# A change to a kernel

A Trainium2 kernel in raw Bass. Each change is traced through the code before it is run; then its result is given, and at the end why.

## The inputs

The reference program's inputs, by name, type and shape:

~~~text
x: float32 [32, 56, 256]
ctx_2048: float32 [32, 1500, 256]
mask_BxS2_ik0: int32 [32, 1500]
g_xattn: float32 [1]
g_ffn: float32 [1]
L0_xattn_Wq: float32 [256, 256]
L0_xattn_bq: float32 [256]
L0_xattn_Wk: float32 [256, 256]
L0_xattn_bk: float32 [256]
L0_xattn_Wv: float32 [256, 256]
L0_xattn_bv: float32 [256]
L0_xattn_Wo: float32 [256, 256]
L0_xattn_bo: float32 [256]
L0_xattn_ln_gamma: float32 [256]
L0_xattn_ln_beta: float32 [256]
L0_xattn_residual_scale: float32 []
L0_ffn_w_router: float32 [256, 8]
L0_ffn_w_fc: float32 [8, 256, 256]
L0_ffn_w_proj: float32 [8, 256, 256]
~~~

## The kernel

This version passes the check below. Parts that the changes do not touch are left out, as marked.

~~~python
import concourse.bass as bass
from concourse import mybir
from contextlib import ExitStack
B, S, D, T = 32, 56, 256, 1500
NH, HD = 16, 16
P = 128
KD = D // P
TC = 125
GC = 4
TG = TC * GC
NG = T // TG
NC = NG * GC
TOK = B * S
NT = TOK // P
NP = B // 2
PW = 2 * S
PG = 2 * NG
PC = 2 * NC
RT = 12
ST = 4
HS = NH // ST
HW = HS * HD
NE = 8
FT = 256
NF = TOK // FT
VW = HD + 1
PB = 6
# ... lines 28 to 34 stand in the diff
BIG = 3.0e38
# ... lines 36 to 42 stand in the diff
    AX = mybir.AxisListType
    with ExitStack() as ctx:
        def sem(name):
            return ctx.enter_context(nc.semaphore(name))
        def sb(name, shape, dt=fp32, scope=ctx):
            return scope.enter_context(nc.sbuf_tensor(name, shape, dt))
        def plain(ap):
            return ap.bitcast(fp32)
        def wait(eng, s, value):
            if not isinstance(value, int) or value > 0:
                eng.wait_ge(s, value)
        def step(f, e):
            return f * NE + e if isinstance(f, int) else None
        yT_hi = sb("yT_hi", [P, KD, TOK], fp32r)
        yT_lo = sb("yT_lo", [P, KD, TOK], fp32r)
        we_hi = sb("we_hi", [P, NW, KD, D], fp32r)
        we_lo = sb("we_lo", [P, NW, KD, D], fp32r)
        w_raw = sb("w_raw", [P, KD, D])
        wo = sb("wo", [P, KD, D])
# ... lines 62 to 68 stand in the diff
        tg = sb("tg", [P, 2])
        rs = sb("rs", [P, 1])
        held = [sb(f"held_{i}", [P, 1]) for i in range(3)]
        xq = sb("xq", [P, D])
        xn = sb("xn", [P, D])
        xr = sb("xr", [P, D])
# ... lines 75 to 84 stand in the diff
        var_e = [sb(f"var_e_{i}", [P, 1]) for i in range(3)]
        rstd = [sb(f"rstd_{i}", [P, 1]) for i in range(3)]
        att = ExitStack()
        wk_hi = sb("wk_hi", [P, KD, D], fp32r, scope=att)
# ... lines 89 to 129 left out
        ffn.close()
        sc_ps = ctx.enter_context(nc.psum_tensor("sc_ps", [P, 4, 512], fp32))
# ... lines 132 to 140 stand in the diff
        mask_in = sem("mask_in")
        wk_in = sem("wk_in")
# ... lines 143 to 161 left out
        k_lo = sem("k_lo")
# ... lines 163 to 165 left out
        scores_done = sem("scores_done")
        exp_done = sem("exp_done")
# ... lines 168 to 175 stand in the diff
        xT_done = sem("xT_done")
        qp_done = sem("qp_done")
# ... lines 178 to 185 stand in the diff
        op_done = sem("op_done")
        dlt_evac = sem("dlt_evac")
# ... lines 188 to 191 left out
        yt_done = sem("yt_done")
        yhi_done = sem("yhi_done")
        ylo_done = sem("ylo_done")
# ... lines 195 to 203 left out
        acc_in = [sem(f"acc_in{i}") for i in range(3)]
# ... lines 205 to 217 left out
        def _(sp):
            sp.dma_start(raw[:, 0, :, :], a["ctxT"][0]).then_inc(raw_in[0], 16)
            sp.dma_start(cst[:, :], a["cst"]).then_inc(cst_in, 16)
            sp.dma_start(wv[:, :, :], a["wv"]).then_inc(wv_in, 16)
            sp.dma_start(mask_i[0:TC, :], a["mask"]).then_inc(mask_in, 16)
            sp.dma_start(raw[:, 1, :, :], a["ctxT"][1]).then_inc(raw_in[1], 16)
            sp.dma_start(wr[:, :, :], a["wr"]).then_inc(wr_split, 16)
            sp.dma_start(wo[:, :, :], a["wo"]).then_inc(wo_in, 16)
# ... lines 226 to 247 stand in the diff
                    .then_inc(acc_in[part], 16)
                if part == 0:
                    pack(NP - 1)
            for f in range(NF):
                sp.wait_ge(acc_done, 2 * NE * (f + 1))
                sp.dma_start(out[:, 2 * f:2 * f + 2, :], acc[:, 2 * f:2 * f + 2, :]).then_inc(out_done, 16)
            sp.wait_ge(out_done, 16 * NF)
        @block.gpsimd
        def _(pool):
# ... lines 257 to 259 left out
            def inv_std(ln, i):
                pool.wait_ge(var_done[ln], i + 1)
                pool.tensor_tensor(rstd[ln][0:PW, :], var_e[ln][0:PW, :], mhalf[0:PW, :], ALU.pow)\
                    .then_inc(rstd_done[ln], 1)
            def x_plus_beta(i):
                pool.wait_ge(xr_in, 16 * i + 16)
                pool.tensor_tensor(xr[0:PW, :], xr[0:PW, :], bet[0:PW, :], ALU.add).then_inc(xb_done, 1)
            def expert_lo(i):
# ... lines 268 to 277 stand in the diff
                    inv_std(2, i - 1)
# ... lines 279 to 287 stand in the diff
                    at = step(f, e)
# ... lines 289 to 301 stand in the diff
            def mm3(ps, w_h, w_l, m_h, m_l, first, last):
                pe.matmul(ps, w_h, m_h, start=first, stop=False)
                pe.matmul(ps, w_h, m_l, start=False, stop=False)
                return pe.matmul(ps, w_l, m_h, start=False, stop=last)
            def k_proj(n, m, s, side=None):
# ... lines 307 to 312 left out
                for k in range(KD):
                    last = mm3(k_ps[:, m, 0:TG], wk_hi[:, k, ws], wk_lo[:, k, ws], c_hi[:, s, k, :], c_lo[:, s, k, :],
                               k == 0, k == KD - 1)
                last.then_inc(kproj_done, 1)
            def v_proj(n, half, s):
# ... lines 318 to 320 left out
                for j in range(2):
                    cs = slice((2 * half + j) * TC, (2 * half + j + 1) * TC)
                    for k in range(KD):
                        last = mm3(v_bank[0:TC, j * D:(j + 1) * D], c_hi[:, s, k, cs], c_lo[:, s, k, cs],
                                   wv_hi[:, k, :], wv_lo[:, k, :], k == 0, k == KD - 1)
                last.then_inc(vproj_done, 1)
# ... lines 327 to 337 stand in the diff
                else:
                    pe.wait_ge(kpart_done, 2 * (n - 1) + half + 1)
                    pe.wait_ge(vpart_done, 2 * (n - 1) + half + 1)
                k_rows = slice(part * HW, (part + 1) * HW)
# ... lines 342 to 362 left out
            def scores(i, c):
# ... lines 364 to 371 left out
                for m in range(KD):
                    for term, (k, q) in enumerate(((kh, q_hi), (kh, q_lo), (kl, q_hi))):
                        for r in range(2):
                            rows = slice(r * HW, (r + 1) * HW)
                            last = pe.matmul(sc_ps[0:TC, 2 * (c % 2) + r, m * HS * S:(m + 1) * HS * S],
                                             k[rows, g % 2, m, cs], q[rows, b, m, :, :], start=term == 0, stop=term == 2)
                last.then_inc(scores_done, 1)
            def pv(i, c):
# ... lines 380 to 385 left out
                for h in range(NH):
                    col, q = divmod(h, ST)
                    at = (h // HS % 2 * KD + h // (2 * HS)) * HS + h % HS
                    last = pe.matmul(o_ps[q * 32:q * 32 + VW, col * S:(col + 1) * S], vst[0:TC, c // GC % 2, c % GC, h, :],
# ... lines 390 to 420 stand in the diff
                both = logit_ps[part][:, t * 2 * NE:(t + 1) * 2 * NE]
                pe.matmul(both, yT_hi[:, 0, ts], wr_2[:, 0, :, :], start=True, stop=False, skip_group_check=True)
                for k in range(KD):
# ... lines 424 to 435 stand in the diff
                    more = not (final and q == PG - 1)
                    if first and q == 1:
                        pe.wait_ge(o_clear, 1)
# ... lines 439 to 446 stand in the diff
                    if first and q == 0:
                        pe.wait_ge(v_evac, 2)
                    scores(i, c + 1)
                    if not more:
                        pe.wait_ge(ylo_done, NP - 1)
                        pe.wait_ge(wr_split, 18)
                        pe.wait_ge(k_lo, KD * B * NG)
                        for t in range(RT):
# ... lines 455 to 475 stand in the diff
            x_transpose(0, first_side)
            pe.wait_ge(wq_in, 16)
            q_proj(0, first_side)
            pe.wait_ge(wlo_done, 1)
            k_proj(0, 0, 0)
            k_proj(0, 1, 0)
# ... lines 482 to 493 stand in the diff
                for m in range(KD):
                    ws = slice(m * P, (m + 1) * P)
                    for k in range(KD):
                        last = mm3(sc_ps[:, e % 2, m * FT:(m + 1) * FT], we_hi[:, 2 * e, k, ws], we_lo[:, 2 * e, k, ws],
                                   yT_hi[:, k, bass.ds(f * FT, FT)], yT_lo[:, k, bass.ds(f * FT, FT)], k == 0, k == KD - 1)
                last.then_inc(fc_done, 1)
            def proj(f, e):
# ... lines 501 to 503 left out
                for t in range(2):
                    ts = slice(t * P, (t + 1) * P)
                    for k in range(KD):
                        last = mm3(sc_ps[:, 2 + e % 2, t * D:(t + 1) * D], h_hi[:, e % NB, k, ts], h_lo[:, e % NB, k, ts],
                                   we_hi[:, 2 * e + 1, k, :], we_lo[:, 2 * e + 1, k, :], k == 0, k == KD - 1)
                last.then_inc(y2_done, 1)
            def experts(f, first=False):
                for e in range(NE):
# ... lines 512 to 529 stand in the diff
            pe.wait_ge(welo_done, NW)
            pe.wait_ge(exp_done, B * NC - 1)
            fc(0, 0)
            for d in range(GC, 0, -1):
# ... lines 534 to 540 stand in the diff
        @block.scalar
        def _(act):
# ... lines 543 to 547 left out
            def ctx_high(n, s, count):
# ... lines 549 to 551 left out
                act.activation(c_hi[:, s, :, :], raw[:, s, :, :], ACT.Copy).then_inc(ctx_hi, 1)
            def exps(i, c):
                n = i * PC + c
                act.wait_ge(scores_done, n + 1)
                wait(act, pv_done, n - PB + 1)
# ... lines 557 to 575 stand in the diff
                act.dma_start(w_raw[:, :, :], a["we"][bass.ds(i, 1)].squeeze(0)).then_inc(wraw_in, 16)
            def expert_hi(i):
                act.wait_ge(wraw_in, 16 * i + 16)
                act.activation(we_hi[:, bass.ds(i, 1), :, :].squeeze(1), w_raw[:, :, :], ACT.Copy).then_inc(wehi_done, 1)
            def load_xq(i):
                wait(act, xn_done, i)
                act.dma_start(xq[0:PW, :], a["x"][bass.ds(i * PW, PW), :]).then_inc(xq_in, 16)
            def load_xr(i):
                wait(act, x1_done, i)
                act.dma_start(xr[0:PW, :], a["x"][bass.ds(i * PW, PW), :]).then_inc(xr_in, 16)
            def store_x1(i):
                act.wait_ge(x1_done, i + 1)
                act.dma_start(x1_dram[bass.ds(i * PW, PW), :], x1[0:PW, :]).then_inc(x1_out, 16)
            def second_of_two(part):
# ... lines 590 to 600 stand in the diff
                        load_xr(i)
                        if not final:
# ... lines 603 to 615 stand in the diff
                        k_hi_evac(i * PG + q + 1, half, (q + 1) % 2)
                    if half == 0:
                        exps(i, 2 * u + 1)
                    if u == 1:
                        expert_hi(i)
                    if u == 11 and final:
                        second_of_two(0)
# ... lines 623 to 636 left out
            for m in range(KD):
# ... lines 638 to 646 stand in the diff
                    at = step(f, e)
                    act.wait_ge(fc_done, u + 1)
                    if not (first and e < 2):
                        act.wait_ge(sq_done, u - 1)
                    act.activation(h_relu[:, e % 2, :, :], sc_ps[:, e % 2, :].rearrange("p (m n) -> p m n", m=KD),
                                   ACT.Relu).then_inc(relu_done, 1)
                    act.wait_ge(sq_done, u + 1)
# ... lines 654 to 670 stand in the diff
        def _(dve):
# ... lines 672 to 676 left out
            def statistics(ln, i, src):
                dve.bn_stats(st6[ln][0:PW, :], src[0:PW, :]).then_inc(ln_step[ln], 1)
                dve.wait_ge(ln_step[ln], 2 * i + 1)
                dve.memset(held[ln][:, :], 0.0)
                dve.bn_aggr(mv[ln][0:PW, :], st6[ln][0:PW, :]).then_inc(ln_step[ln], 1)
                dve.wait_ge(ln_step[ln], 2 * i + 2)
# ... lines 683 to 688 stand in the diff
                dve.wait_ge(k_hi, KD * n + m + 1)
                dve.scalar_tensor_tensor(kl[:, s, m, :], k_ps[:, m, 0:TG], bk[:, m:m + 1], plain(kh[:, s, m, :]),
                                         ALU.add, ALU.subtract).then_inc(k_lo, 1)
# ... lines 692 to 695 left out
            def v_evac_step(n, half, s):
                v_bank = first_v[half] if isinstance(n, int) and n == 0 else v_ps
                dve.wait_ge(vproj_done, 2 * n + half + 1)
                wait(dve, pv_done, (n - 2) * GC + 2 * half + 2)
                shape = [TC, 2, NH, HD]
                dve.tensor_tensor(vst[0:TC, s, 2 * half:2 * half + 2, :, 0:HD],
# ... lines 702 to 709 stand in the diff
            def q_split(i, b):
                n = 2 * i + b
                src = qT[:, :, b * S:(b + 1) * S]
                dve.wait_ge(qT_done, i + 1)
                wait(dve, q_ready, 2 * n)
                dve.tensor_copy(q_rnd[:, :, :], src).then_inc(q_step, 1)
                dve.wait_ge(q_step, 2 * n + 1)
                dve.tensor_tensor(q_rem[:, :, :], src, plain(q_rnd[:, :, :]), ALU.subtract).then_inc(q_step, 1)
            def q_high(i, b):
                n = 2 * i + b
                dve.wait_ge(q_step, 2 * n + 2)
                wait(dve, scores_done, NC * (n - 1))
                q_diagonal(q_hi, b, plain(q_rnd[:, :, :]))
            def q_low(i, b):
                dve.wait_ge(q_step, 2 * (2 * i + b) + 2)
                q_diagonal(q_lo, b, q_rem[:, :, :])
            def q_diagonal(dst, b, part):
                shape = [P, KD, HS, S]
                dve.tensor_tensor(dst[:, b, :, :, :], part.unsqueeze(2).to_broadcast(shape),
                                  hmask[:, :].unsqueeze(1).unsqueeze(3).to_broadcast(shape), ALU.mult).then_inc(q_ready, 1)
            def o_evac_step(i, b):
                dve.wait_ge(pv_done, NC * (2 * i + b + 1))
                if b == 0:
# ... lines 733 to 755 stand in the diff
                statistics(1, i, dlt)
            def x_after(i):
                normalised(1, i, dlt, dlt).then_inc(x1_step, 1)
                dve.wait_ge(x1_step, 2 * i + 1)
                dve.tensor_tensor(dlt[0:PW, :], dlt[0:PW, :], gam[0:PW, :], ALU.mult).then_inc(x1_step, 1)
                dve.wait_ge(x1_step, 2 * i + 2)
                dve.wait_ge(xb_done, i + 1)
                wait(dve, x1_out, 16 * i)
                dve.tensor_tensor(x1[0:PW, :], dlt[0:PW, :], xr[0:PW, :], ALU.add).then_inc(x1_done, 1)
            def x_after_statistics(i):
                dve.wait_ge(x1_done, i + 1)
# ... lines 767 to 773 stand in the diff
                shape = [P, t1 - t0, NE]
                revs = rev_e[:, :].unsqueeze(1).to_broadcast(shape)
                return t0, t1, revs, (lambda b: b[:, t0:t1].unsqueeze(2).to_broadcast(shape))
            def route_largest(part, top, pick):
# ... lines 778 to 804 left out
            def clip(i, c):
# ... lines 806 to 873 stand in the diff
            dve.wait_ge(xq_in, 16)
            statistics(0, 0, xq)
            normalised(0, 0, xn, xq).then_inc(xn_done, 1)
# ... lines 877 to 883 left out
            q_split(0, 0)
            q_high(0, 0)
            q_low(0, 0)
            dve.wait_ge(mask_in, 16)
# ... lines 888 to 894 stand in the diff
                v_evac_step(0, half, 0)
            dve.memset(o_ps[:, :], 0.0).then_inc(o_clear, 1)
            dve.memset(held[0][:, :], 0.0).then_inc(ylo_done, 1)
# ... lines 898 to 906 left out
            dve.wait_ge(wr_split, 17)
# ... lines 908 to 916 stand in the diff
                for t in range(2):
# ... lines 918 to 923 left out
            def experts(f, first=False):
                for e in range(NE):
                    u = f * NE + e
                    dve.wait_ge(relu_done, u + 1)
                    if not (first and e < 2):
                        dve.wait_ge(hlo_done, u - 1)
                    r = h_relu[:, e % 2, :, :]
                    dve.tensor_tensor(h_sq[:, e % 2, :, :], r, r, ALU.mult).then_inc(sq_done, 1)
                    if e >= 2:
                        accumulate(f, e - 2)
                    elif not first:
                        accumulate(f - 1, NE - 2 + e)
                    beside_experts(step(f, e))
            def beside_experts(at):
# ... lines 938 to 972 stand in the diff
def kernel(x, ctx_2048, mask_BxS2_ik0, g_xattn, g_ffn, L0_xattn_Wq, L0_xattn_bq, L0_xattn_Wk, L0_xattn_bk,
           L0_xattn_Wv, L0_xattn_bv, L0_xattn_Wo, L0_xattn_bo, L0_xattn_ln_gamma, L0_xattn_ln_beta,
           L0_xattn_residual_scale, L0_ffn_w_router, L0_ffn_w_fc, L0_ffn_w_proj):
    import numpy as np
# ... lines 977 to 985 left out
    wo = np.ascontiguousarray(np.asarray(L0_xattn_Wo).T.reshape(KD, 2, ST, HD, D).transpose(2, 1, 3, 0, 4))
    r = np.arange(P)
    arrays = {
# ... lines 989 to 991 left out
        "wk": rows(np.asarray(L0_xattn_Wk).T), "wv": rows(np.asarray(L0_xattn_Wv).T), "wq": rows(np.asarray(L0_xattn_Wq).T),
        "wo": wo.reshape(P, KD, D), "wr": rows(L0_ffn_w_router),
        "we": np.ascontiguousarray(np.stack([rows(L0_ffn_w_fc), rows(L0_ffn_w_proj)], 1).reshape(NW, P, KD, D)),
        "rows": np.concatenate([row(v) for v in (L0_xattn_bv, L0_xattn_bo, L0_xattn_ln_gamma, L0_xattn_ln_beta,
# ... lines 996 to 1002 stand in the diff
    }
    nc = bacc.Bacc("TRN2", target_bir_lowering=False, num_devices=1)
    args = {k: nc.dram_tensor(f"in_{k}", v.shape, mybir.dt.from_np(v.dtype), kind="ExternalInput").ap()
# ... lines 1006 to 1012 stand in the diff
~~~

## The check

Each version is built for the chip and then run in the instruction-level simulator with its race detector on. The run must end, and the outputs must be finite and agree with the reference within bounds. A version can fail by a data race, a semaphore race, a deadlock, NaN or inf, wrong values, a read of memory that it has not written, or a refusal by the build. The simulator fills memory that was never written with NaN and refuses most reads of bytes that still belong to an earlier tile.

## Change 1, to the kernel above

~~~diff
--- before.py
+++ after.py
@@ -28,7 +28,7 @@
 UN = PC // 2
 NW = 2 * NE
 NB = 4
-CST = (P, P, NE, HS, KD, KD)
+CST = (P, NE, HS, KD, KD)
 EPS = 1e-5
 EXP_HI = 5.184705528587072e21
 EXP_LO = 1.9287498479639178e-22
@@ -36,7 +36,7 @@
 FAR = 1.0e30
 SCALE = HD ** -0.5
 RES_SCALE_MAX = 0.3
-def gated_cross_attention_moe(nc, a, x1_dram, out):
+def gated_cross_attention_moe(nc, a, x1_dram, sums_dram, inv_dram, out):
     fp32, fp32r, i32 = mybir.dt.float32, mybir.dt.float32r, mybir.dt.int32
     ALU = mybir.AluOpType
     ACT = mybir.ActivationFunctionType
@@ -62,7 +62,7 @@
         wr = sb("wr", [P, KD, NE])
         wr_2 = sb("wr_2", [P, KD, 2, NE], fp32r)
         cst = sb("cst", [P, sum(CST)])
-        ident, sumsel, rev_e, hmask, bk, bq = (cst[:, sum(CST[:i]):sum(CST[:i + 1])] for i in range(len(CST)))
+        ident, rev_e, hmask, bk, bq = (cst[:, sum(CST[:i]):sum(CST[:i + 1])] for i in range(len(CST)))
         rowv = sb("rowv", [P, 4 * D + 3])
         bv, bo, gam, bet = (rowv[:, i * D:(i + 1) * D] for i in range(4))
         gates = rowv[:, 4 * D:4 * D + 3]
@@ -75,10 +75,8 @@
         dlt = sb("dlt", [P, D])
         x1 = sb("x1", [P, D])
         ctxo = sb("ctxo", [P, ST, PW])
-        sum_hi = sb("sum_hi", [P, ST, PW], fp32r)
-        sum_lo = sb("sum_lo", [P, ST, PW], fp32r)
-        sumsel_r = sb("sumsel_r", [P, P], fp32r)
         rec = sb("rec", [P, ST, PW])
+        sums = sb("sums", [ST * ST * PW // HD, HD])
         mhalf = sb("mhalf", [P, 1])
         st6 = [sb(f"st6_{i}", [P, 6]) for i in range(3)]
         mv = [sb(f"mv_{i}", [P, 2]) for i in range(3)]
@@ -132,9 +130,9 @@
         k_ps = ctx.enter_context(nc.psum_tensor("k_ps", [P, KD, 512], fp32))
         v_ps = ctx.enter_context(nc.psum_tensor("v_ps", [P, 512], fp32))
         o_ps = ctx.enter_context(nc.psum_tensor("o_ps", [P, 512], fp32))
-        side_ps = k_ps[:, 0, :]
-        logit_ps = [k_ps[:, 1, :], o_ps[:, :]]
-        first_side = sc_ps[:, 0, :]
+        side_ps = [k_ps[:, 1, 0:KD * PW], k_ps[:, 1, KD * PW:512]]
+        logit_ps = [k_ps[:, 0, :], o_ps[:, :]]
+        first_side = sc_ps[:, 0, 0:KD * PW]
         first_v = [v_ps[:, :], sc_ps[:, 3, :]]
         cst_in = sem("cst_in")
         row_in = sem("row_in")
@@ -168,8 +166,6 @@
         clip_done = sem("clip_done")
         pv_done = sem("pv_done")
         o_evac = sem("o_evac")
-        sum_split = sem("sum_split")
-        sel_done = sem("sel_done")
         xq_in = sem("xq_in")
         xn_done = sem("xn_done")
         xt_done = sem("xt_done")
@@ -178,8 +174,10 @@
         qT_done = sem("qT_done")
         xr_in = sem("xr_in")
         xb_done = sem("xb_done")
-        sum_done = sem("sum_done")
-        sum_evac = sem("sum_evac")
+        sums_out = sem("sums_out")
+        sums_in = sem("sums_in")
+        inv_out = sem("inv_out")
+        inv_in = sem("inv_in")
         rec_done = sem("rec_done")
         norm_done = sem("norm_done")
         packed = sem("packed")
@@ -226,22 +224,40 @@
             def load_group(n, s):
                 wait(sp, ctx_split, KD * (n - 1))
                 sp.dma_start(raw[:, s, :, :], a["ctxT"][bass.ds(n, 1)].squeeze(0)).then_inc(raw_in[s], 16)
+            def gather_sums(i):
+                sp.wait_ge(o_evac, 2 * i + 2)
+                sp.dma_start(sums_dram, ctxo[HD:P:32, :, :].rearrange("q c n -> q (c n)")).then_inc(sums_out, 16)
+                sp.wait_ge(sums_out, 16 * (i + 1))
+                sp.dma_start(sums[:, :], sums_dram.rearrange("q (j k) -> (q j) k", k=HD)).then_inc(sums_in, 16)
+            def spread_inverses(i):
+                sp.wait_ge(rec_done, i + 1)
+                sp.dma_start(inv_dram.rearrange("q (j k) -> (q j) k", k=HD), sums[:, :]).then_inc(inv_out, 16)
+                sp.wait_ge(inv_out, 16 * (i + 1))
+                wait(sp, op_done, i)
+                for q in range(ST):
+                    sp.dma_start(rec[q * 32:(q + 1) * 32, :, :].rearrange("p c n -> p (c n)"),
+                                 inv_dram[q:q + 1, :].squeeze(0).partition_broadcast(32)).then_inc(inv_in, 16)
             def pack(i):
                 sp.wait_ge(norm_done, i + 1)
                 for q in range(ST):
                     sp.dma_start(rec[q * 32 + HD:q * 32 + 2 * HD, 0:ST:2, :],
                                  rec[q * 32:q * 32 + HD, 1:ST:2, :]).then_inc(packed, 16)
+            def pair(i):
+                for q in range(PG):
+                    if q == 4:
+                        gather_sums(i - 1)
+                    load_group(i * PG + q, q % 2)
+                    if q == 4:
+                        spread_inverses(i - 1)
+                pack(i - 1)
             for n in range(2, PG):
                 load_group(n, n % 2)
-            for q in range(PG):
-                load_group(PG + q, q % 2)
+            pair(1)
             with sp.Fori(2, NP) as i:
-                for q in range(PG):
-                    load_group(i * PG + q, q % 2)
-                    if q == 0:
-                        pack(i - 2)
-            pack(NP - 2)
+                pair(i)
             sp.wait_ge(pv_done, B * NC)
+            gather_sums(NP - 1)
+            spread_inverses(NP - 1)
             for part, (t0, t1, pairs) in enumerate(((0, 2, NP - 1), (2, RT, NP - 1), (RT, NT, NP))):
                 sp.wait_ge(x1_out, 16 * pairs)
                 sp.dma_start(acc[:, t0:t1, :], x1_dram[t0 * P:t1 * P, :].rearrange("(t p) d -> p t d", p=P))\
@@ -268,10 +284,12 @@
                 pool.wait_ge(wehi_done, i + 1)
                 pool.tensor_tensor(we_lo[:, bass.ds(i, 1), :, :].squeeze(1), w_raw[:, :, :],
                                    plain(we_hi[:, bass.ds(i, 1), :, :].squeeze(1)), ALU.subtract).then_inc(welo_done, 1)
-            def pair(i, first=False, final=False):
+            def pair(i, first=False, late=False):
                 expert_lo(i)
-                if not final:
+                if first:
                     inv_std(0, i + 1)
+                if not late:
+                    inv_std(0, i + 2)
                 if not first:
                     x_plus_beta(i - 1)
                     inv_std(1, i - 1)
@@ -279,9 +297,10 @@
             inv_std(0, 0)
             pool.wait_ge(scale_done, 4)
             pair(0, first=True)
-            with pool.Fori(1, NP - 1) as i:
+            with pool.Fori(1, NP - 2) as i:
                 pair(i)
-            pair(NP - 1, final=True)
+            pair(NP - 2, late=True)
+            pair(NP - 1, late=True)
             def h_low(f):
                 for e in range(NE):
                     u = f * NE + e
@@ -289,13 +308,14 @@
                     pool.wait_ge(hhi_done, u + 1)
                     pool.tensor_tensor(h_lo[:, e % NB, :, :], h_sq[:, e % 2, :, :], plain(h_hi[:, e % NB, :, :]),
                                        ALU.subtract).then_inc(hlo_done, 1)
-                    if at == 5:
+                    if at == 7:
                         x_plus_beta(NP - 1)
                         inv_std(1, NP - 1)
-                    if at == 6:
+                    if at == 8:
                         inv_std(2, NP - 1)
             h_low(0)
-            with pool.Fori(1, NF) as f:
+            h_low(1)
+            with pool.Fori(2, NF) as f:
                 h_low(f)
         @block.tensor
         def _(pe):
@@ -327,11 +347,11 @@
             def kv_terms(s, k):
                 return ((wk_hi, c_hi[:, s, k, :]), (wk_hi, c_lo[:, s, k, :]), (wk_lo, c_hi[:, s, k, :])), \
                        ((c_hi[:, s, k, :], wv_hi), (c_hi[:, s, k, :], wv_lo), (c_lo[:, s, k, :], wv_hi))
-            def kv_part(n, half, s, part, side=None):
+            def kv_part(n, half, s, part, freed=()):
                 if part == 0:
                     if half == 0:
                         pe.wait_ge(ctx_split, KD * (n + 1))
-                    if side:
+                    for side in freed:
                         wait(pe, *side)
                     wait(pe, k_lo, KD * (n - 1) + half + 1)
                     wait(pe, v_evac, 2 * n + half)
@@ -390,31 +410,27 @@
                                      prob[0:TC, c % PB, at * S:(at + 1) * S], start=(c % NC == 0 and col == 0),
                                      stop=(c % NC == NC - 1), skip_group_check=True)
                 last.then_inc(pv_done, 1)
-            def x_transpose(i, bank=side_ps):
+            def x_transpose(i, bank=side_ps[0]):
                 pe.wait_ge(xn_done, i + 1)
                 for k in range(KD):
                     last = pe.transpose(bank[:, k * PW:(k + 1) * PW], xn[0:PW, k * P:(k + 1) * P], ident[0:PW, 0:PW])
                 last.then_inc(xt_done, 1)
-            def q_proj(i, bank=side_ps):
+            def q_proj(i, bank=side_ps[0]):
                 pe.wait_ge(xT_done, i + 1)
                 for m in range(KD):
                     for k in range(KD):
                         last = pe.matmul(bank[:, m * PW:(m + 1) * PW], wq[:, k, m * P:(m + 1) * P], xnT[:, k, :],
                                          start=(k == 0), stop=(k == KD - 1))
                 last.then_inc(qp_done, 1)
-            def spread_sums(i):
-                pe.wait_ge(sum_split, 4 * i + 4)
-                pe.matmul(side_ps[:, 0:ST * PW], sumsel_r[:, :], sum_hi[:, :, :], start=True, stop=False)
-                pe.matmul(side_ps[:, 0:ST * PW], sumsel_r[:, :], sum_lo[:, :, :], start=False, stop=True).then_inc(sum_done, 1)
             def out_proj(i):
                 pe.wait_ge(packed, 16 * ST * (i + 1))
                 for k in range(KD):
-                    last = pe.matmul(side_ps[0:PW, 0:D], rec[:, 2 * k, :], wo[:, k, :], start=(k == 0), stop=(k == KD - 1))
+                    last = pe.matmul(side_ps[1][0:PW, 0:D], rec[:, 2 * k, :], wo[:, k, :], start=(k == 0), stop=(k == KD - 1))
                 last.then_inc(op_done, 1)
             def y_transpose(i):
                 pe.wait_ge(y_done, i + 1)
                 for k in range(KD):
-                    last = pe.transpose(side_ps[:, k * PW:(k + 1) * PW], dlt[0:PW, k * P:(k + 1) * P], ident[0:PW, 0:PW])
+                    last = pe.transpose(side_ps[1][:, k * PW:(k + 1) * PW], dlt[0:PW, k * P:(k + 1) * P], ident[0:PW, 0:PW])
                 last.then_inc(yt_done, 1)
             def router(part, t):
                 ts = slice(t * P, (t + 1) * P)
@@ -424,12 +440,18 @@
                     pe.matmul(both[:, 0:NE], yT_lo[:, k, ts], wr_2[:, k, 0, :], start=False, stop=False, skip_group_check=True)
                 pe.matmul(both, yT_hi[:, 1, ts], wr_2[:, 1, :, :], start=False, stop=True, skip_group_check=True)\
                     .then_inc(lg_done, 1)
-            def pair(i, first=False, final=False):
-                freed = {}
+            def pair(i):
+                first, late, final = i == 0, i >= NP - 2, i == NP - 1
+                freed = {3: [], 5: []}
                 if not first:
-                    freed.update({0: (ylo_done, i), 2: (sum_evac, i), 8: (dlt_evac, i)})
+                    freed[3].append((dlt_evac, i))
+                    freed[5].append((ylo_done, i + 1))
                 if not final:
-                    freed.update({4: (xT_done, i + 2), 6: (qT_done, i + 2)})
+                    freed[3].append((qT_done, i + 2))
+                if not late:
+                    freed[5].append((xT_done, i + 3))
+                if first:
+                    freed[1] = [(xT_done, 2)]
                 for q in range(PG):
                     n = i * PG + q + 1
                     c, slot = GC * q, (q + 1) % 2
@@ -439,8 +461,9 @@
                     if not (first and q == 0):
                         for d in range(GC, 0, -1):
                             pv(*((i, c - d) if q > 0 else (i - 1, PC - d)))
+                    beside_pv(i, q, first, late, final)
                     if more:
-                        kv_part(n, 0, slot, 0, freed.get(2 * q))
+                        kv_part(n, 0, slot, 0)
                     scores(i, c)
                     if more:
                         kv_part(n, 0, slot, 1)
@@ -455,21 +478,21 @@
                             router(0, t)
                     scores(i, c + 2)
                     if more:
-                        kv_part(n, 1, slot, 0)
-                        pe.wait_ge(k_lo, KD * n + 1)
-                    beside_scores(i, q, first, final)
+                        kv_part(n, 1, slot, 0, freed.get(q, ()))
                     scores(i, c + 3)
                     if more:
                         kv_part(n, 1, slot, 1)
-            def beside_scores(i, q, first, final):
-                if q == 0 and not first:
-                    spread_sums(i - 1)
-                if q == 1 and not final:
-                    x_transpose(i + 1)
-                if q == 2 and not final:
+            def beside_pv(i, q, first, late, final):
+                if q in (3, 5) or (first and q == 1):
+                    pe.wait_ge(k_lo, KD * (i * PG + q + 1))
+                if first and q == 1:
+                    x_transpose(1)
+                if q == 3 and not final:
                     q_proj(i + 1)
                 if q == 3 and not first:
                     out_proj(i - 1)
+                if q == 5 and not late:
+                    x_transpose(i + 2)
                 if q == 5 and not first:
                     y_transpose(i - 1)
             pe.wait_ge(cst_in, 16)
@@ -482,12 +505,10 @@
             pe.wait_ge(wlo_done, 2)
             for half in range(2):
                 v_proj(0, half, 0)
-            pair(0, first=True)
+            pair(0)
             pe.wait_ge(wo_in, 16)
-            pe.wait_ge(sel_done, 1)
-            for i in range(1, NP - 1):
+            for i in range(1, NP):
                 pair(i)
-            pair(NP - 1, final=True)
             def fc(f, e):
                 u = f * NE + e
                 wait(pe, relu_done, u - 1)
@@ -512,18 +533,16 @@
                     at = step(f, e)
                     if not (first and e == 0):
                         fc(f, e)
-                    if at == 1:
-                        pe.wait_ge(ylo_done, NP)
-                        spread_sums(NP - 1)
                     if e >= 2:
                         proj(f, e - 2)
                     elif not first:
                         proj(f - 1, NE - 2 + e)
-                    if at == 5:
+                    if at == 7:
+                        pe.wait_ge(ylo_done, NP)
                         out_proj(NP - 1)
-                    if at == 9:
+                    if at == 11:
                         y_transpose(NP - 1)
-                    if at == 12:
+                    if at == 14:
                         pe.wait_ge(ylo_done, NP + 1)
                         for t in range(RT, NT):
                             router(1, t)
@@ -534,7 +553,8 @@
                 pv(NP - 1, PC - d)
             experts(0, first=True)
             experts(1)
-            with pe.Fori(2, NF) as f:
+            experts(2)
+            with pe.Fori(3, NF) as f:
                 experts(f)
             proj(NF - 1, NE - 2)
             proj(NF - 1, NE - 1)
@@ -557,19 +577,15 @@
                 act.activation(prob[0:TC, c % PB, :].rearrange("p (c n) -> p c n", c=2),
                                sc_ps[0:TC, 2 * (c % 2):2 * (c % 2) + 2, 0:NH * S // 2], ACT.Exp,
                                scale=SCALE, bias=m_bias[0:TC, bass.ds(n, 1)]).then_inc(exp_done, 1)
-            def x_transposed(i, bank=side_ps):
+            def x_transposed(i, bank=side_ps[0]):
                 act.wait_ge(xt_done, i + 1)
+                wait(act, yt_done, i - 2)
                 wait(act, qp_done, i)
                 act.activation(xnT[:, :, :], bank[:, 0:KD * PW].rearrange("p (k n) -> p k n", k=KD),
                                ACT.Copy).then_inc(xT_done, 1)
-            def sums_spread(i):
-                act.wait_ge(sum_done, i + 1)
-                wait(act, op_done, i)
-                act.activation(rec[:, :, :], side_ps[:, 0:ST * PW].rearrange("p (c n) -> p c n", c=ST),
-                               ACT.Copy).then_inc(sum_evac, 1)
             def y_transposed(i):
                 act.wait_ge(yt_done, i + 1)
-                act.activation(yT_hi[:, :, bass.ds(i * PW, PW)], side_ps[:, 0:KD * PW].rearrange("p (k n) -> p k n", k=KD),
+                act.activation(yT_hi[:, :, bass.ds(i * PW, PW)], side_ps[1][:, 0:KD * PW].rearrange("p (k n) -> p k n", k=KD),
                                ACT.Copy).then_inc(yhi_done, 1)
             def load_matrix(i):
                 wait(act, welo_done, i)
@@ -590,11 +606,13 @@
                 cols = slice(0, RT) if part == 0 else slice(RT, NT)
                 act.wait_ge(diff_done, part + 1)
                 act.activation(e21[:, cols], e21[:, cols], ACT.Exp).then_inc(e21_done, 1)
-            def pair(i, first=False, final=False):
+            def pair(i, first=False, late=False, final=False):
                 for u in range(UN):
                     q, half = divmod(u, 2)
-                    if u == 0 and not final:
+                    if first and u == 0:
                         load_xq(i + 1)
+                    if u == 2 and not late:
+                        load_xq(i + 2)
                     if u == 10:
                         if not first:
                             store_x1(i - 1)
@@ -603,13 +621,13 @@
                             load_matrix(i + 1)
                     if half == 0 and not (final and q >= PG - 2):
                         ctx_high(i * PG + q + 2, q % 2, i * NG + q // 2 + 2)
+                    if first and u == 2:
+                        x_transposed(1)
+                    if u == 10 and not late:
+                        x_transposed(i + 2)
+                    if u == 10 and not first:
+                        y_transposed(i - 1)
                     exps(i, 2 * u)
-                    if u == 1 and not first:
-                        sums_spread(i - 1)
-                    if u == 3 and not final:
-                        x_transposed(i + 1)
-                    if u == 11 and not first:
-                        y_transposed(i - 1)
                     if half == 1:
                         exps(i, 2 * u + 1)
                     if not (final and q == PG - 1):
@@ -638,9 +656,10 @@
                 k_hi_evac(0, m, 0)
             act.wait_ge(m_ready, 1)
             pair(0, first=True)
-            with act.Fori(1, NP - 1) as i:
+            with act.Fori(1, NP - 2) as i:
                 pair(i)
-            pair(NP - 1, final=True)
+            pair(NP - 2, late=True)
+            pair(NP - 1, late=True, final=True)
             def hidden(f, first=False):
                 for e in range(NE):
                     u = f * NE + e
@@ -654,17 +673,16 @@
                     if not (first and e < NB):
                         act.wait_ge(y2_done, u - NB + 1)
                     act.activation(h_hi[:, e % NB, :, :], h_sq[:, e % 2, :, :], ACT.Copy).then_inc(hhi_done, 1)
-                    if at == 0:
-                        sums_spread(NP - 1)
-                    if at == 7:
+                    if at == 9:
                         store_x1(NP - 1)
-                    if at == 9:
+                    if at == 11:
                         y_transposed(NP - 1)
-                    if at == 15:
+                    if at == 17:
                         second_of_two(1)
             hidden(0, first=True)
             hidden(1)
-            with act.Fori(2, NF) as f:
+            hidden(2)
+            with act.Fori(3, NF) as f:
                 hidden(f)
             act.wait_ge(x1_out, 16 * NP)
         @block.vector
@@ -683,6 +701,8 @@
                 dve.tensor_scalar(var_e[ln][0:PW, :], mv[ln][0:PW, 1:2], EPS, None, ALU.add).then_inc(var_done[ln], 1)
             def normalised(ln, i, dst, src):
                 dve.wait_ge(rstd_done[ln], i + 1)
+                if ln == 0:
+                    wait(dve, xt_done, i)
                 return dve.tensor_scalar(dst[0:PW, :], src[0:PW, :], mv[ln][0:PW, 0:1], rstd[ln][0:PW, :],
                                          ALU.subtract, ALU.mult)
             def k_lo_evac(n, m, s):
@@ -702,8 +722,9 @@
                                   v_bank[0:TC, :].rearrange("p (j h d) -> p j h d", j=2, h=NH),
                                   bv[0:TC, :].rearrange("p (h d) -> p h d", h=NH).unsqueeze(1).to_broadcast(shape),
                                   ALU.add).then_inc(v_evac, 1)
-            def q_evac(i, bank=side_ps):
+            def q_evac(i, bank=side_ps[0]):
                 dve.wait_ge(qp_done, i + 1)
+                wait(dve, op_done, i - 1)
                 wait(dve, q_step, 4 * i)
                 dve.tensor_tensor(qT[:, :, :], bank[:, 0:KD * PW].rearrange("p (m n) -> p m n", m=KD),
                                   bq[:, :].unsqueeze(2).to_broadcast([P, KD, PW]), ALU.add).then_inc(qT_done, 1)
@@ -733,23 +754,15 @@
                     wait(dve, norm_done, i)
                 dve.tensor_copy(ctxo[:, :, b * S:(b + 1) * S],
                                 o_ps[:, 0:ST * S].rearrange("p (c n) -> p c n", c=ST)).then_inc(o_evac, 1)
-            def sums_split(i, b):
-                n, cols = 2 * i + b, slice(b * S, (b + 1) * S)
-                dve.wait_ge(o_evac, n + 1)
-                wait(dve, sum_done, i)
-                dve.tensor_copy(sum_hi[:, :, cols], ctxo[:, :, cols]).then_inc(sum_split, 1)
-                dve.wait_ge(sum_split, 2 * n + 1)
-                dve.tensor_tensor(sum_lo[:, :, cols], ctxo[:, :, cols], plain(sum_hi[:, :, cols]),
-                                  ALU.subtract).then_inc(sum_split, 1)
-            def inverse(i, col):
-                dve.wait_ge(sum_evac, i + 1)
-                dve.reciprocal(rec[:, col, :], rec[:, col, :]).then_inc(rec_done, 1)
+            def inverse(i):
+                dve.wait_ge(sums_in, 16 * (i + 1))
+                dve.reciprocal(sums[:, :], sums[:, :]).then_inc(rec_done, 1)
             def divide(i):
-                dve.wait_ge(rec_done, ST * (i + 1))
+                dve.wait_ge(inv_in, 16 * ST * (i + 1))
                 dve.tensor_tensor(rec[:, :, :], ctxo[:, :, :], rec[:, :, :], ALU.mult).then_inc(norm_done, 1)
             def delta(i):
                 dve.wait_ge(op_done, i + 1)
-                dve.scalar_tensor_tensor(dlt[0:PW, :], side_ps[0:PW, 0:D], rs[0:PW, 0:1], bo[0:PW, :],
+                dve.scalar_tensor_tensor(dlt[0:PW, :], side_ps[1][0:PW, 0:D], rs[0:PW, 0:1], bo[0:PW, :],
                                          ALU.mult, ALU.add).then_inc(dlt_evac, 1)
             def delta_statistics(i):
                 dve.wait_ge(dlt_evac, i + 1)
@@ -767,7 +780,7 @@
                 statistics(2, i, x1)
             def y_low(i):
                 dve.wait_ge(yhi_done, i + 1)
-                dve.tensor_tensor(yT_lo[:, :, bass.ds(i * PW, PW)], side_ps[:, 0:KD * PW].rearrange("p (k n) -> p k n", k=KD),
+                dve.tensor_tensor(yT_lo[:, :, bass.ds(i * PW, PW)], side_ps[1][:, 0:KD * PW].rearrange("p (k n) -> p k n", k=KD),
                                   plain(yT_hi[:, :, bass.ds(i * PW, PW)]), ALU.subtract).then_inc(ylo_done, 1)
             def route_parts(part):
                 t0, t1 = (0, RT) if part == 0 else (RT, NT)
@@ -806,68 +819,75 @@
                 dve.wait_ge(exp_done, i * PC + c + 1)
                 p = prob[0:TC, c % PB, :]
                 dve.tensor_scalar(p, p, EXP_LO, EXP_HI, ALU.max, ALU.min).then_inc(clip_done, 1)
-            def pair(i, first=False, final=False):
+            def pair(i, first=False, late=False, final=False):
                 for u in range(UN):
                     q, half = divmod(u, 2)
-                    before_clips(i, u, first, final)
+                    more = not (final and q == PG - 1)
+                    before_clips(i, u, first, late, final)
                     if not (final and q >= PG - 2):
                         ctx_low(i * PG + q + 2, half, q % 2)
-                    clip(i, 2 * u)
-                    if u == 11 and not first:
+                    if u == 10 and not first:
                         y_low(i - 1)
-                    if half == 1:
+                    if half == 0:
+                        if more:
+                            v_evac_step(i * PG + q + 1, half, (q + 1) % 2)
+                        clip(i, 2 * u)
+                        if more:
+                            k_lo_evac(i * PG + q + 1, half, (q + 1) % 2)
                         clip(i, 2 * u + 1)
-                    if not (final and q == PG - 1):
-                        v_evac_step(i * PG + q + 1, half, (q + 1) % 2)
-                        k_lo_evac(i * PG + q + 1, half, (q + 1) % 2)
-                    if half == 0:
+                    else:
+                        clip(i, 2 * u)
                         clip(i, 2 * u + 1)
-            def before_clips(i, u, first, final):
+                        if more:
+                            v_evac_step(i * PG + q + 1, half, (q + 1) % 2)
+                            k_lo_evac(i * PG + q + 1, half, (q + 1) % 2)
+            def x_statistics(i):
+                dve.wait_ge(xq_in, 16 * (i + 1))
+                statistics(0, i, xq)
+            def before_clips(i, u, first, late, final):
                 if u == 0:
+                    if first:
+                        x_statistics(1)
+                    q_split(i, 1)
                     if not first:
                         o_evac_step(i - 1, 1)
-                        sums_split(i - 1, 1)
-                    q_split(i, 1)
                 if u == 1:
+                    if first:
+                        normalised(0, 1, xn, xq).then_inc(xn_done, 1)
                     q_high(i, 1)
                 if u == 2:
-                    if not final:
-                        dve.wait_ge(xq_in, 16 * (i + 2))
-                        statistics(0, i + 1, xq)
                     q_low(i, 1)
                     if not first:
-                        inverse(i - 1, 0)
-                if u == 3:
-                    if not final:
-                        normalised(0, i + 1, xn, xq).then_inc(xn_done, 1)
+                        inverse(i - 1)
+                if u == 4:
                     if not first:
-                        inverse(i - 1, 1)
-                if u == 4 and not first:
-                    inverse(i - 1, 2)
-                    inverse(i - 1, 3)
-                if u == 5 and not first:
-                    divide(i - 1)
-                if u == 5 and not final:
-                    q_evac(i + 1)
+                        divide(i - 1)
+                    if not late:
+                        x_statistics(i + 2)
+                if u == 5 and not late:
+                    normalised(0, i + 2, xn, xq).then_inc(xn_done, 1)
                 if u == 6:
                     o_evac_step(i, 0)
-                    sums_split(i, 0)
-                if u == 6 and not final:
-                    q_split(i + 1, 0)
-                if u == 7 and not first:
-                    delta(i - 1)
-                if u == 7 and not final:
-                    q_high(i + 1, 0)
-                if u == 8:
+                    if not final:
+                        q_evac(i + 1)
+                    if not first:
+                        delta(i - 1)
+                if u == 7:
                     if not first:
                         delta_statistics(i - 1)
                     if not final:
-                        q_low(i + 1, 0)
-                if u == 9 and not first:
+                        q_split(i + 1, 0)
+                if u == 8 and not first:
                     x_after(i - 1)
-                    x_after_statistics(i - 1)
+                if u == 9:
+                    if not first:
+                        x_after_statistics(i - 1)
+                    if not final:
+                        q_high(i + 1, 0)
                 if u == 10 and not first:
                     normalised(2, i - 1, dlt, x1).then_inc(y_done, 1)
+                if u == 11 and not final:
+                    q_low(i + 1, 0)
                 if final and u == 11:
                     route_largest(0, top1, pick1)
                     route_largest(0, top2, pick2)
@@ -888,7 +908,6 @@
             dve.tensor_scalar(m_bias[0:TC, :], mask_i[0:TC, :], 0.5, -FAR, ALU.is_le, ALU.mult).then_inc(m_ready, 1)
             dve.wait_ge(row_in, 16)
             dve.wait_ge(ones_done, 2)
-            dve.tensor_copy(sumsel_r[:, :], sumsel[:, :]).then_inc(sel_done, 1)
             for m in range(KD):
                 k_lo_evac(0, m, 0)
             for half in range(2):
@@ -908,9 +927,10 @@
             dve.tensor_tensor(wr_2[:, :, 1, :], wr[:, :, :], plain(wr_2[:, :, 0, :]), ALU.subtract).then_inc(wr_split, 1)
             dve.wait_ge(scale_done, 4)
             pair(0, first=True)
-            with dve.Fori(1, NP - 1) as i:
+            with dve.Fori(1, NP - 2) as i:
                 pair(i)
-            pair(NP - 1, final=True)
+            pair(NP - 2, late=True)
+            pair(NP - 1, late=True, final=True)
             def accumulate(f, e):
                 u = f * NE + e
                 dve.wait_ge(y2_done, u + 1)
@@ -938,35 +958,34 @@
                 if at == 0:
                     route_weights(0)
                     o_evac_step(NP - 1, 1)
-                    sums_split(NP - 1, 1)
-                    inverse(NP - 1, 0)
-                    inverse(NP - 1, 1)
                 if at == 1:
-                    inverse(NP - 1, 2)
-                    inverse(NP - 1, 3)
+                    dve.wait_ge(acc_in[0], 16)
+                if at == 2:
+                    inverse(NP - 1)
+                if at == 4:
                     divide(NP - 1)
-                    dve.wait_ge(acc_in[0], 16)
-                if at == 5:
+                if at == 7:
                     delta(NP - 1)
                     delta_statistics(NP - 1)
-                if at == 6:
+                    dve.wait_ge(acc_in[1], 16)
+                if at == 8:
                     x_after(NP - 1)
                     x_after_statistics(NP - 1)
-                if at == 7:
+                if at == 9:
                     normalised(2, NP - 1, dlt, x1).then_inc(y_done, 1)
-                    dve.wait_ge(acc_in[1], 16)
-                if at == 10:
+                if at == 12:
                     y_low(NP - 1)
-                if at == 13:
+                if at == 15:
                     route_largest(1, top1, pick1)
-                if at == 14:
+                if at == 16:
                     route_largest(1, top2, pick2)
-                if at == 15:
+                if at == 17:
                     route_weights(1)
                     dve.wait_ge(acc_in[2], 16)
             experts(0, first=True)
             experts(1)
-            with dve.Fori(2, NF) as f:
+            experts(2)
+            with dve.Fori(3, NF) as f:
                 experts(f)
             accumulate(NF - 1, NE - 2)
             accumulate(NF - 1, NE - 1)
@@ -996,7 +1015,6 @@
                                                  g_xattn, g_ffn, L0_xattn_residual_scale)], 1),
         "cst": np.ascontiguousarray(np.concatenate([
             np.eye(P, dtype=np.float32),
-            (r[:, None] == r[None, :] // 32 * 32 + HD).astype(np.float32),
             np.tile(NE - np.arange(NE, dtype=np.float32), (P, 1)),
             (r[:, None] % HW // HD == np.arange(HS)[None, :]).astype(np.float32),
             np.asarray(L0_xattn_bk).reshape(KD, P).T, np.asarray(L0_xattn_bq).reshape(KD, P).T], 1)),
@@ -1006,7 +1024,9 @@
             for k, v in arrays.items()}
     out = nc.dram_tensor("out_y", (P, NT, D), mybir.dt.float32, kind="ExternalOutput").ap()
     x1_dram = nc.dram_tensor("x1_scratch", (TOK, D), mybir.dt.float32, kind="Internal").ap()
-    gated_cross_attention_moe(nc, args, x1_dram, out)
+    sums_dram = nc.dram_tensor("sums_scratch", (ST, ST * PW), mybir.dt.float32, kind="Internal").ap()
+    inv_dram = nc.dram_tensor("inv_scratch", (ST, ST * PW), mybir.dt.float32, kind="Internal").ap()
+    gated_cross_attention_moe(nc, args, x1_dram, sums_dram, inv_dram, out)
     got = run_bass_kernel_spmd(nc, [{f"in_{k}": v for k, v in arrays.items()}], core_ids=[0])
     y = got.results[0]["out_y"]
     return np.ascontiguousarray(y.transpose(1, 0, 2)).reshape(B, S, D)
~~~

### Trace

1. The hunks, in diff order.
- `CST` drops the `sumsel` block, and `ident, rev_e, hmask, bk, bq` shift to match. The host `cst` array drops the same block. `sum_hi`, `sum_lo`, `sumsel_r` go; `sums` [112, 16] and the DRAM tensors `sums_dram`, `inv_dram` (4, 448) come.
- `side_ps` becomes two column ranges of `k_ps[:, 1]` (0:224 and 224:512). `logit_ps[0]` moves to `k_ps[:, 0]`.
- Semaphores `sums_out`, `sums_in`, `inv_out`, `inv_in` replace `sum_split`, `sel_done`, `sum_done`, `sum_evac`.
- SP gets `gather_sums`, `spread_inverses`, `pair`, and a new tail after the pairs.
- Pool's `inv_std(0, ...)` runs one pair further ahead; the tail thresholds become 7 and 8.
- PE's `beside_scores` becomes `beside_pv`, with new `freed` lists; its tail steps are 7, 11, 14.
- ACT's `x_transposed` and `y_transposed` move to u == 10, and `sums_spread` goes.
- DVE's clips, evacuations and side work are reordered. The tail becomes acc_in[0] at 1, inverse at 2, divide at 4, delta at 7 and onward. Two experts calls are peeled to three.

2. Shapes. `ST * ST * PW // HD` = 4·4·112/16 = 112 partitions of 16 floats, 1792 values. `ctxo[HD:P:32]` picks partitions 16, 48, 80, 112, each 4·112 = 448 values, so 1792 too. `HD` is the 17th row of each VW = 17 block, the denominator. The DMA steps partitions through dim 0 only. `side_ps[1]` has 288 columns, and `out_proj` needs 256. Sizes agree.

3. Does the shared bank `k_ps[:, 1]` let PE write while ACT or DVE reads? The Trainium skill's PSUM page says that two engines in one bank and quadrant at once collide, disjoint columns included. At q = 3 PE runs `q_proj(i+1)` then `out_proj(i-1)`. `q_evac(i+1)` has `wait(dve, op_done, i - 1)`, evaluated as op_done ≥ i, so both have finished. At q = 5, `x_transposed(i+2)` waits yt_done ≥ i, which is `y_transpose(i-1)`. Those reads start after both PE writes.

4. Is the bank free again before K projection half 1? `freed[3]` holds dlt_evac ≥ i and qT_done ≥ i+2. `freed[5]` holds ylo_done ≥ i+1 (one increment comes from the `held[0]` memset) and xT_done ≥ i+3. In the other direction, `beside_pv` waits `k_lo, KD * (i * PG + q + 1)`, all groups up to i·6+q. For i = 0, q = 1 that is 4, matching groups 0 and 1. Both directions are guarded.

5. First pair: can DVE at u = 1 hang on `normalised(0, 1)`? It needs rstd_done[0] ≥ 2, from Pool after `expert_lo(0)`, from ACT's `expert_hi(0)` at u = 1. ACT reaches it after exps 0 to 3 and the K evacuation of group 1 half 1. PE supplies that once v_evac reaches 3, given by DVE at u = 0. Nothing in the printed chain needs DVE's u = 1. No cycle there.

6. xn and xq reuse: `normalised(0, i)` waits xt_done ≥ i, and `load_xq(i+2)` waits xn_done ≥ i+2. Pair 0 handles rows 1 and 2, the loop reaches i = 13 and row 15, and pairs 14 and 15 are late. Counts match on Pool, PE, ACT and DVE.

7. SP in a middle pair i. `gather_sums(i-1)` waits o_evac ≥ 2i, given by DVE at u = 0. `load_group(6i+4)` waits for group 6i+2 split, u = 1. `spread_inverses(i-1)` waits rec_done ≥ i, given by DVE `inverse(i-1)` at u = 2 after sums_in. DVE at u = 4 waits inv_in ≥ 64i. Then `load_group(6i+5)` needs the u = 3 split, and `pack(i-1)` needs norm_done ≥ i from u = 4. PE at q = 3 takes packed, and DVE at u = 6 takes op_done. This order runs through.

8. Reuse of the DRAM scratch and rec. `inv_dram` is read by the four broadcasts; inv_in feeds `divide`, then norm_done, which `pack` awaits on SP before the next write. `rec` is rewritten only after op_done. The DMA page requires a completion semaphore between dependent DMAs, and `sp.wait_ge(sums_out, ...)` and `sp.wait_ge(inv_out, ...)` are those waits.

9. The tail on SP, in program order:
`sp.wait_ge(pv_done, B * NC)`, `gather_sums(NP - 1)`, `spread_inverses(NP - 1)`, and only then the `part` loop, whose DMA carries `.then_inc(acc_in[part], 16)`. `spread_inverses(15)` begins with `sp.wait_ge(rec_done, 16)`. Who supplies the sixteenth increment? `inverse(i)` increments rec_done once. Pairs 1 to 15 run inverse(0) to inverse(14), so rec_done = 15 on leaving the pairs. The sixteenth is `inverse(NP - 1)`.

10. The tail on DVE. `experts(0, first=True)` calls `beside_experts(step(f, e))` with at = 0, 1, 2 and so on:
- at 0: `route_weights(0)`, `o_evac_step(15, 1)`; o_evac becomes 32, so SP's gather proceeds and sums_in reaches 256.
- at 1: `dve.wait_ge(acc_in[0], 16)`.
- at 2: `inverse(NP - 1)`.
acc_in[0] is 0 at this point, since its only printed increment is on the SP DMA behind `spread_inverses(15)`. SP stands at rec_done ≥ 16 with the value 15. DVE stands at acc_in[0] ≥ 16 with the value 0, and the increment of rec_done lies behind it in its in-order queue.

11. Could something break the cycle? Another issuer of acc part 0 would have to exist; the store and loads of ACT's printed functions do not touch `acc`, and the loop on SP is the visible producer. Before the change SP's tail had no dependency on DVE's tail ahead of part 0. Timing cannot help: both waits are on later instructions of the other queue. PE and ACT then stop as well, since sq_done no longer advances.

12. Other tail places: `pack(15)` follows part 0 and needs norm_done 16 from at 4, also never reached. The router's move to `k_ps[:, 0]` waits k_lo ≥ KD·B·NG, so that bank is evacuated. Neither adds an earlier fault.

13. Weighing: the pair loop traces clean in the printed lines, with no earlier race or unwritten read found. The tail cycle between SP (rec_done 16) and DVE (acc_in[0] 16) is certain on every schedule. The forecast is a deadlock after the sixteen pairs, at the second expert step.

Verdict before the run: it deadlocks (chance of passing: 3 in 100).

### Result

The version deadlocked.

~~~text
DeadlockException: Deadlock detected!
simulate(): machine quiescent with 18 timeline(s) still parked — deadlock:
  core 0 I-195: parked on SemWait { wait: SyncWait { sync_type: semaphore, id: 145, ant_name: Some("rec_done"), wait_mode: sem_ge_imm, wait_value: Some(16), wait_reg: None }, receive_overhead_ns: 0 }
  core 0 I-20435: parked on SemWait { wait: SyncWait { sync_type: semaphore, id: 179, ant_name: Some("hlo_done"), wait_mode: sem_ge_imm, wait_value: Some(3), wait_reg: None }, receive_overhead_ns: 12 }
  core 0 I-22157: parked on SemWait { wait: SyncWait { sync_type: semaphore, id: 177, ant_name: Some("sq_done"), wait_mode: sem_ge_imm, wait_value: Some(3), wait_reg: None }, receive_overhead_ns: 8 }
  core 0 I-23424: parked on SemWait { wait: SyncWait { sync_type: semaphore, id: 172, ant_name: Some("acc_in0"), wait_mode: sem_ge_imm, wait_value: Some(16), wait_reg: None }, receive_overhead_ns: 11 }
  core 0 I-298: parked on SemWait { wait: SyncWait { sync_type: semaphore, id: 178, ant_name: Some("hhi_done"), wait_mode: sem_ge_imm, wait_value: Some(3), wait_reg: None }, receive_overhead_ns: 35 }
[cut]
~~~

## Trying a fix

Steps 9 and 10 found it: I-195 is SP's `rec_done` 16 in `spread_inverses(NP - 1)`, I-23424 is DVE's `acc_in0` 16 ahead of `inverse(NP - 1)`. Part 0 must load before the round trip, because `accumulate(0, 0)` precedes that inverse. The message is cut.

~~~diff
--- before.py
+++ after.py
@@ -257,6 +257,4 @@
                 pair(i)
             sp.wait_ge(pv_done, B * NC)
-            gather_sums(NP - 1)
-            spread_inverses(NP - 1)
             for part, (t0, t1, pairs) in enumerate(((0, 2, NP - 1), (2, RT, NP - 1), (RT, NT, NP))):
                 sp.wait_ge(x1_out, 16 * pairs)
@@ -264,4 +262,6 @@
                     .then_inc(acc_in[part], 16)
                 if part == 0:
+                    gather_sums(NP - 1)
+                    spread_inverses(NP - 1)
                     pack(NP - 1)
             for f in range(NF):
~~~

Part 0 needs only `pv_done` 384 and `x1_out` 240, both supplied without DVE's tail. DVE then passes step 1, `inverse` runs at 2, `divide` at 4, and `pack` feeds PE's step 7. Part 1 follows `pack`, before DVE needs it at 7; part 2 needs the store at 9. No count or space changes. The remaining risk is a race in the expert tail, which the deadlock hid, or wrong values; the printed waits show neither. Chance of passing: 86 in 100.

The patched version passed the check.

The run confirms that the cycle is gone and that the simulator finds no second fault; the patched version was not run on a chip. The patch cures the fault and keeps the DRAM round trip. Part 1's load still stands behind that trip. "Part 0 must load before the round trip" is too strong: it holds only while the inverse stays behind DVE's wait for `acc_in[0]`. Moving `inverse(NP - 1)` ahead of the `acc_in[0]` wait in step 1 is another place to mend, not run.

## Why change 1 failed

The code decides the case: the increment that each queue waits for stands behind a wait on the other queue, and an in-order queue cannot reach past its own wait. Before the change nothing on SP ahead of the part 0 load waited for DVE's expert tail, so DVE's wait there was always answered. A chip would hang too (not run), since the debugging page of the Trainium skill names unsatisfiable semaphore waits as a cause of hangs.

The trace in hindsight. Steps 9 and 10 decided it, and they hold. Recounting gives the same values elsewhere: 112·16 = 1792 sums, o_evac 32, sums_in 256, inv_in 64i, and k_lo 4 for pair 0 at q = 1. Step 11's doubt about another issuer of the first acc load rested partly on left-out lines; the parked acc_in0 wait settles it. The run of change 1 got past the sixteen pairs, which agrees with steps 5 to 7. The patched version keeps those pair lines, and its pass supports the bank guards of steps 3 and 4 for the simulator only.

To carry over. When a blocking round trip between two engines is inserted into a queue's tail, list every increment issued behind it on that queue, and check that the other engine waits for none of them, directly or through a third queue, before the instruction that answers the round trip.
